# A change to a kernel

A Trainium2 kernel in raw Bass. Each change is traced through the code before it is run; then its result is given, and at the end why.

## The inputs

From the reference program:

~~~python
kernel_name = 'mk_decoder_preln_d1_seqx_r4_d37e57'
~~~

The reference program's inputs, by name, type and shape:

~~~text
x: float32 [4, 1024, 256]
ctx_1024: float32 [4, 77, 256]
L0_attn_time_decay: float32 [64]
L0_attn_time_first: float32 [64]
L0_attn_W_key: float32 [64, 256]
L0_attn_W_value: float32 [64, 256]
L0_attn_W_output: float32 [256, 64]
L0_attn_W_shift: float32 [256, 256]
L0_attn_shift_gate: float32 [256]
L0_attn_ln_w: float32 [256]
L0_attn_ln_b: float32 [256]
L0_xattn_wq: float32 [256, 256]
L0_xattn_bq: float32 [256]
L0_xattn_wk: float32 [256, 256]
L0_xattn_bk: float32 [256]
L0_xattn_wv: float32 [256, 256]
L0_xattn_bv: float32 [256]
L0_xattn_wo: float32 [256, 256]
L0_xattn_bo: float32 [256]
L0_ffn_Wg: float32 [16, 256]
L0_ffn_bg: float32 [16]
L0_ffn_Wgu: float32 [16, 256, 512]
L0_ffn_bgu: float32 [16, 512]
L0_ffn_Wd: float32 [16, 256, 256]
L0_ffn_bd: float32 [16, 256]
~~~

## The kernel

This version passes the check below. Parts that the changes do not touch are left out, as marked.

~~~python
from contextlib import ExitStack
import concourse.bass as bass
from concourse import mybir
ALU = mybir.AluOpType
ACT = mybir.ActivationFunctionType
AX = mybir.AxisListType
F32 = mybir.dt.float32
F16 = mybir.dt.float16
I32 = mybir.dt.int32
U32 = mybir.dt.uint32
ds = bass.ds
P = 128
D = 256
DC = D // P
B, T, KEYS = 4, 1024, 77
NTOK = B * T
TILES = NTOK // P
TPB = T // P
SHIFT_TILES = TPB // 2
S = 64
# ... lines 21 to 28 stand in the diff
NEXP, TOPK, E = 16, 2, 256
F = 2 * E
CAP = NTOK + P
NSLOT = (TOPK * NTOK + NEXP * (P - 1)) // P
EARLY_GROUPS = GROUPS - 2
EARLY = (TOPK * EARLY_GROUPS * GTOK - NEXP * (P - 1)) // P
TAB1_STEPS, TAB2_STEPS = 19, 26
XS_ROWS = NEXP * CAP + P
ROW = D + 2
# ... lines 38 to 46 left out
IN = 4
# ... lines 48 to 54 left out
C_WSH = _cols(DC * D)
# ... lines 56 to 60 left out
C_WQ = _cols(DC * D)
# ... lines 62 to 67 left out
Q_WK, Q_WV, Q_BV, Q_CTX = 0, DC * D, 2 * DC * D, 2 * DC * D + D
Q_ALL = Q_CTX + DC * B * KEYS
PW = 512
PIECES = 3
NPIECE = NEXP * PIECES
A_PIECES = 2 * PIECES
# ... lines 74 to 76 left out
W_DOWN, LOW = 2 * 2 * PW, PW
WEX = 2 * PIECES * PW
def build_decoder(nc, x, cst, kvc, wexp, bexp, out):
    xs_rows = nc.dram_tensor("xs_rows", (XS_ROWS, ROW), F32, kind="Internal").ap()
# ... lines 81 to 83 left out
    with ctx:
        def sb(name, shape, dt):
            return ctx.enter_context(nc.sbuf_tensor(name, shape, dt))
        def sem(name):
            return ctx.enter_context(nc.semaphore(name))
        X = sb("X", [P, TILES, D], F32)
# ... lines 90 to 101 stand in the diff
        ON16 = sb("ON16", [P, P], F16)
        BEX = sb("BEX", [P, F + E], F16)
# ... lines 104 to 106 left out
        ECAP = sb("ECAP", [P, NEXP], F32)
        RW = sb("RW", [P, TOPK, TILES], F32)
# ... lines 109 to 115 stand in the diff
        def tiles(v):
            return v.rearrange("p (k d) -> p k d", k=16)
        def turned(v):
            return v.rearrange("p (c t) -> p c t", c=DC)
        def halves(v):
# ... lines 121 to 142 stand in the diff
        META = old(0, IN * 2).rearrange("p (b w) -> p b w", b=IN)
        OHT = old(8, P // 2, F16)
        TAB = old(72, 2 * P, I32)
# ... lines 146 to 148 left out
        DIAG = old(350, P // 2, F16)
        EXB = old(414, P)
        def free(at, n, dt=F32):
# ... lines 152 to 156 left out
        CW = free(578, 13 * NEXP).rearrange("p (a e) -> p a e", e=NEXP)
# ... lines 158 to 163 left out
        KVC = spare(NEXP - 2, 2)
# ... lines 165 to 167 left out
        SCR = spare(7, 1)[:, F + E:]
# ... lines 169 to 172 left out
        XN = [tiles(ar(0, 16 * D)), tiles(w2[:, 0:16 * D])]
        XNT = [turned(ar(4096, 16 * D)), turned(w2[:, 16 * D:])]
        XST = [halves(ar(4096, 16 * D)), halves(w2[:, 16 * D:])]
        RS = sb("RS", [P, 2, 2, 16], F32)
        MVQ = sb("MVQ", [P, TILES, 2], F32)
        RSQ = sb("RSQ", [P, 2, TILES], F32)
        STAT3 = sb("STAT3", [P, GT, 6], F32)
# ... lines 180 to 187 stand in the diff
        IF = sb("IF", [P, GT, TOPK], F32)
        MS = sb("MS", [P, TOPK, GT, NEXP], F32)
        MS16 = sb("MS16", [P, GT, NEXP], F16)
        TOKF = sb("TOKF", [P, TILES], F32)
        SLF = sb("SLF", [P, TOPK, GT], F32)
        SLOT = sb("SLOT", [P, 2, TOPK, GT], I32)
# ... lines 194 to 200 stand in the diff
        WK = [WA, WB]
        MXB = MXP[:, :].rearrange("p (b n) -> p b n", b=2)
# ... lines 203 to 218 stand in the diff
            w_split""".split()
        names += """a_stat a_aggr a_rs a_nrm a_turn a_ev a_sh a_xg a_xs a_stat2 a_aggr2 a_rs2 a_kv a_tanh a_exp
            a_wkv a_scan a_out a_x1 stq vaq rsq_r root_s""".split()
        names += """xq_r t_mm xqT_r q_mm qh_r ql_r mx_mm mx_r mh_s mh_r mt_mm mT_r sc_mm exp_r pv_mm rec_s at_r
# ... lines 223 to 231 left out
        XTIN = [s[f"xts{i}"] for i in range(IN)]
        YSC = [s[f"ysc{i}"] for i in range(IN)]
        XIN = [s[f"xin{i}"] for i in range(4)]
        WIN = [s["w_in0"], s["w_in1"]]
# ... lines 236 to 242 left out
        def pad(eng, half, i):
            r = eng.value_load(RUNI[0:1, half * NEXP // 2 + i:half * NEXP // 2 + i + 1], min_val=0, max_val=XS_ROWS - P)
            eng.dma_start(xs_rows[ds(r, P), :], PAD).then_inc(s[f"pads{half}"], 16)
        @block.sync
        def _(sp):
# ... lines 248 to 250 left out
            sp.dma_start(CST[:, :], cst).then_inc(s["cst_in"], 16)
# ... lines 252 to 254 left out
            sp.dma_start(KVC[:, 0:Q_ALL], kvc).then_inc(s["kvc_in"], 16)
            sp.dma_start(BRAW[0:2 * NEXP, 0:F + E], bexp).then_inc(s["bex_in"], 16)
            def wload(e, q, h):
                if not (isinstance(h, int) and h == 0):
                    sp.wait_ge(WIN[q], 16 * h)
                sp.dma_start(w_words[:, ds(e * (PIECES * PW), PIECES * PW)].rearrange("p (n w) -> p n w", w=PW),
                             wexp[ds(e * PIECES, PIECES)].rearrange("n p w -> p n w")).then_inc(WIN[q], 16)
# ... lines 262 to 264 left out
            sp.wait_ge(s["v_sb"], B)
            for b in range(B):
                for m in range(DC):
                    sp.dma_start(v_flat[b, m].rearrange("(h k) e -> k h e", k=KEYS),
                                 VSB[:, b, m * P:(m + 1) * P].rearrange("p (h e) -> p h e", h=HG))\
                        .then_inc(s["v_out"], 16)
            sp.wait_ge(s["v_out"], 16 * B * DC)
            def vload(b, first=False):
                if not first:
# ... lines 274 to 286 stand in the diff
                wload(h * 2 + 1, 1, h)
            with sp.Fori(1, B) as b:
# ... lines 289 to 292 left out
            xs_halves = xs_rows.bitcast(F16)
            def load(n, q, first=False):
                row = sp.value_load(TAB[0:1, ds(P + n, 1)], min_val=0, max_val=XS_ROWS - P)
# ... lines 296 to 302 stand in the diff
                if n == EARLY - NEXP // 2 - 1:
                    sp.wait_ge(s["c_tab"], 1)
                    sp.wait_ge(s["pad_r"], 2)
                    sp.dma_start(xs_rows[NEXP * CAP:XS_ROWS, :], PAD).then_inc(s["pads0"], 16)
                if EARLY - NEXP // 2 - 1 <= n < EARLY - 1:
                    pad(sp, 0, n - (EARLY - NEXP // 2 - 1))
            sp.wait_ge(s["pads0"], 16 * (NEXP // 2 + 1))
            sp.wait_ge(s["pads1"], 16 * (NEXP // 2))
# ... lines 311 to 333 left out
        def _(pool):
            n1 = [0]
            def c1(ins):
                n1[0] += 1
                ins.then_inc(s["consts1"], 1)
            def sel(v, op, base, pattern, cm, fill=0.0):
                pool.wait_ge(s["consts1"], n1[0])
# ... lines 341 to 345 left out
            pool.wait_ge(s["consts1"], n1[0])
# ... lines 347 to 357 left out
                step(3, pool.tensor_tensor(rs[:, 1], rs[:, 0], mv[:, :, 0], ALU.mult))
                return pool.tensor_scalar(rs[:, 1], rs[:, 1], -1.0, 0.0, ALU.mult, ALU.add)
# ... lines 360 to 370 stand in the diff
            c1(pool.iota(TOK[:, :], [[P, TILES]], base=0, channel_multiplier=1))
            pool.wait_ge(s["consts1"], n1[0])
            c1(pool.tensor_scalar(TOKF[:, :], TOK[:, :], float(TOPK), 0.0, ALU.mult, ALU.add))
            c1(pool.iota(SCR[:, 700:700 + NEXP].bitcast(I32), [[1, NEXP]], base=0, channel_multiplier=0))
            pool.wait_ge(s["consts1"], n1[0])
            c1(pool.tensor_copy(IOTA[:, :], SCR[:, 700:700 + NEXP].bitcast(I32)))
            pool.wait_ge(s["consts1"], n1[0])
            c1(pool.tensor_scalar(ECAP[:, :], IOTA[:, :], float(CAP), 0.0, ALU.mult, ALU.add))
            pool.wait_ge(s["consts1"], n1[0])
# ... lines 380 to 390 left out
            def roots_2(p):
                for h in range(2):
                    u = 2 * p + h
                    pool.wait_ge(s["a_aggr2"], u + 1)
                    root(MVA[:, p, 8 * h:8 * h + 8], RS[:, p, :, 8 * h:8 * h + 8], 4 + u).then_inc(s["a_rs2"], 1)
# ... lines 396 to 398 left out
            def split(n, q):
                pool.wait_ge(s["w_hi"], n + 1).then_inc(s["pool_past"], 1)
                w = W16[:, ds(n, 1), :, :].rearrange("p a v w -> p (a v) w")
                pool.tensor_tensor(w[:, 1], STG[:, q], w[:, 0], ALU.subtract).then_inc(s["w_split"], 1)
            roots_2(1)
            def kcur(b, bp):
                if not (isinstance(b, int) and b < 2):
                    pool.wait_ge(s["sc_mm"], (b - 1) * (4 * NCH))
                for m in range(DC):
# ... lines 408 to 423 stand in the diff
                pool.wait_ge(s["vaq"], stage)
                root(MVQ[:, at:at + n], RSQ[:, :, at:at + n], 8 + u).then_inc(s["rsq_r"], 1)
# ... lines 426 to 428 left out
            for n in range(A_PIECES):
                split(n, n % 2)
            def add_bo(g):
                pool.wait_ge(s["xq_r"], 4 * g + 4)
                for j in range(GT):
                    xt = X[:, ds(g * GT + j, 1), :].rearrange("p a d -> p (a d)")
                    ins = pool.tensor_tensor(xt, xt, CST[:, C_BO:C_BO + D], ALU.add)
# ... lines 436 to 439 left out
            def low_rows(g, par):
                pool.wait_ge(s["hi_r"], g + 1)
                for j in range(GT):
                    hl = RB[:, par, j, 0:D].bitcast(F16).rearrange("p (v d) -> p v d", v=2)
                    ins = pool.tensor_tensor(hl[:, 1], X3[:, j, :], hl[:, 0], ALU.subtract)
                ins.then_inc(s["lo_r"], 1)
            def scatter(g, par, j0=0, j1=GT):
# ... lines 447 to 449 left out
                for j in range(j0, j1):
                    for k in range(TOPK):
                        pool.indirect_dma_start(
                            xs_rows, bass.IndirectOffsetOnAxis(ap=SLOT[:, par, k, j:j + 1], axis=0),
                            RB[:, par, j, :], None, bounds_check=XS_ROWS - 1, oob_is_err=True)\
                            .then_inc(SCT[par], 16)
# ... lines 456 to 509 left out
        def _(act):
# ... lines 511 to 515 left out
            def whi(n, q, e_sem, loaded):
                act.wait_ge(e_sem, loaded).then_inc(s["act_past"], 1)
                if not (isinstance(n, int) and n < 2):
                    act.wait_ge(s["w_split"], n - 1).then_inc(s["act_past"], 1)
                act.activation(STG[:, q], w_words[:, ds(n * PW, PW)], ACT.Copy, scale=WSC).then_inc(s["w_scaled"], 1)
                act.wait_ge(s["w_scaled"], n + 1).then_inc(s["act_past"], 1)
                act.activation(W16[:, ds(n, 1), 0, :].rearrange("p a w -> p (a w)"), STG[:, q], ACT.Copy)\
                    .then_inc(s["w_hi"], 1)
# ... lines 524 to 541 left out
            def stage_2(p, h):
                act.wait_ge(s["a_rs2"], 2 * p + h + 1)
# ... lines 544 to 550 left out
            def wkv_exp(w):
# ... lines 552 to 556 left out
                act.activation(TW, TW, ACT.Exp, scale=SMALL[:, 4:5], bias=SMALL[:, 4:5]).then_inc(s["a_exp"], 1)
# ... lines 558 to 572 left out
            def norm_q(g, j, first=False):
                if j == 0:
                    if not first:
                        act.wait_ge(s["t_mm"], 2 * g).then_inc(s["act_past"], 1)
                    if not isinstance(g, int) or g >= 3:
                        act.wait_ge(s["lo_r"], g - 2).then_inc(s["act_past"], 1)
                        act.wait_ge(s["t3_mm"], 2 * (g - 2)).then_inc(s["act_past"], 1)
                act.activation(XQ[:, j, :], X[:, ds(g * GT + j, 1), :].rearrange("p a d -> p (a d)"), ACT.Identity,
                               scale=RSQ[:, 0, ds(g * GT + j, 1)], bias=RSQ[:, 1, ds(g * GT + j, 1)])\
                    .then_inc(s["xq_r"], 1)
# ... lines 583 to 588 left out
            def evac_q(g, par, banks=WK):
                for m in range(DC):
                    act.wait_ge(s["q_mm"], 2 * g + m + 1)
                    act.activation(QH[:, par, m], banks[m][:, :], ACT.Identity, bias=CST[:, C_BQ + m:C_BQ + m + 1])\
                        .then_inc(s["qh_r"], 1)
            def evac_m(g):
                act.wait_ge(s["mt_mm"], g + 1)
                for h in range(2):
# ... lines 597 to 607 stand in the diff
                for j in range(GT):
                    act.activation(X3[:, j, :], X[:, ds(g * GT + j, 1), :].rearrange("p a d -> p (a d)"),
                                   ACT.Identity, scale=RS3[:, 0, j:j + 1], bias=RS3[:, 1, j:j + 1])\
                        .then_inc(s["xn3_r"], 1)
            def rows_hi(g, par, k):
                if not (isinstance(k, int) and k == 0):
                    act.wait_ge(SCT[par], k * (16 * TOPK * GT)).then_inc(s["act_past"], 1)
# ... lines 615 to 624 left out
            def pair_exp(g):
                act.wait_ge(s["rd_s"], g + 1)
                act.activation(RD[:, 1, :], RD[:, 0, :], ACT.Exp).then_inc(s["rd_e"], 1)
            def body(g, b, par, out=True, log=True, attn=True, nxt=True):
                first = isinstance(g, int) and g == 0
# ... lines 630 to 637 stand in the diff
                    for k in range(PIECES):
                        whi(g * (2 * PIECES) + (A_PIECES + k), k % 2, WIN[0], g * 16 + 32)
                if nxt:
                    evac_t(g + 1)
                if attn and not nxt:
                    for c in range(NCH):
                        exps(g, 1, c)
                if out:
                    norm_3(g - 1)
                    rows_hi(g - 1, 1 - par, b - 1 + par)
                if nxt:
                    evac_q(g + 1, 1 - par)
# ... lines 650 to 658 stand in the diff
                    evac_t3(g - 1)
            act.wait_ge(s["a_kv"], 2)
            act.wait_ge(s["rsq_r"], 1)
            for j in range(GT):
                norm_q(0, j, True)
            wkv_exp(3)
            evac_t(0, SC)
# ... lines 666 to 685 left out
            def c_y(n, k, t):
# ... lines 687 to 689 left out
                act.activation(CY[:, k], YP[k % 2][:, 0:D], ACT.Copy, scale=1.0 / YS).then_inc(s["cy_r"], 1)
# ... lines 691 to 733 left out
        def _(pe):
            def turn_a(u, p, k):
# ... lines 736 to 738 left out
                for c in range(DC):
                    mm = pe.transpose(TRA[u % 2][:, c * P:(c + 1) * P], XN[p][:, k, c * P:(c + 1) * P], ID32[:, :])
                mm.then_inc(s["a_turn"], 1)
            def shift(p, turns):
                for n, k in enumerate(ORDER):
# ... lines 744 to 747 left out
                    for c in range(DC):
                        mm = pe.matmul(SHA[n % 2][:, 0:D], XNT[p][:, c, o * P:(o + 1) * P], cst_w(C_WSH, D, c),
# ... lines 750 to 759 left out
            def project(p, h, turns=iter(())):
# ... lines 761 to 767 left out
                for kv in range(2):
                    for c in range(DC):
                        for bb in range(2):
                            mm = pe.matmul(KVA[w % 2][kv][S * bb:S * bb + S, :],
# ... lines 772 to 780 left out
            def output(p, h):
                pe.wait_ge(s["a_scan"], 2 * p + h + 1)
                for r in range(4):
# ... lines 784 to 787 left out
                    for q in range(2):
                        t0 = (2 * (r % 2) + q) * P
                        mm = pe.matmul(OUA[r % 2][:, q * D:(q + 1) * D], ST[S * bb:S * bb + S, h, t0:t0 + P],
# ... lines 791 to 797 left out
            for kv in range(2):
                for hh in range(2):
                    for c in range(DC):
                        mm = pe.matmul(WA[S * hh:S * hh + S, 400 + kv:401 + kv],
                                       CST[:, C_WKV + c * 2 * S + kv * S:C_WKV + c * 2 * S + kv * S + S],
                                       CST[:, C_LNB + c:C_LNB + c + 1], start=(c == 0), stop=(c == DC - 1))
            pe.wait_ge(s["kvc_in"], 16)
            for m in range(DC):
                for c in range(DC):
                    mm = pe.matmul(WK[m][:, 0:B * KEYS], KVC[:, Q_WK + c * D + m * P:Q_WK + c * D + (m + 1) * P],
                                   KVC[:, Q_CTX + c * B * KEYS:Q_CTX + (c + 1) * B * KEYS],
                                   start=(c == 0), stop=(c == DC - 1))
                mm.then_inc(s["k_mm"], 1)
            for b in range(B):
# ... lines 812 to 814 left out
                for c in range(DC):
                    at = Q_CTX + c * B * KEYS + b * KEYS
                    mm = pe.matmul(v[0:KEYS, 0:D], KVC[:, at:at + KEYS], KVC[:, Q_WV + c * D:Q_WV + (c + 1) * D],
                                   start=(c == 0), stop=(c == DC - 1))
                mm.then_inc(s["v_mm"], 1)
            shift(1, turns_2(0, (0, 1)))
            pe.wait_ge(s["kv_bias_ready"], 1)
            pe.wait_ge(s["v_sb"], B)
# ... lines 823 to 830 left out
            def turn(src, ready, g, mm_sem, banks=WK):
                for r in range(2):
                    pe.wait_ge(ready, 4 * g + 2 * (r + 1))
                    for j in range(2):
                        for c in range(DC):
                            at = (j * DC + c) * P
                            mm = pe.transpose(banks[r][:, at:at + P], src[:, 2 * r + j, c * P:(c + 1) * P], ID32[:, :])
                    mm.then_inc(mm_sem, 1)
# ... lines 839 to 844 left out
            def s1_q(g, banks=WK):
                pe.wait_ge(s["xqT_r"], 2 * g + 2)
                for m in range(DC):
                    for c in range(DC):
                        mm = pe.matmul(banks[m][:, :], CST[:, C_WQ + c * D + m * P:C_WQ + c * D + (m + 1) * P],
                                       XQT[:, c, :], start=(c == 0), stop=(c == DC - 1))
                    mm.then_inc(s["q_mm"], 1)
            def s1_max(g, par, b, bp):
                for u in range(16):
                    j, m, half = u // 4, u // 2 % 2, u % 2
                    if u == 0:
                        pe.wait_ge(s["qh_r"], 2 * g + 2)
# ... lines 857 to 889 stand in the diff
                if m == 0:
# ... lines 891 to 904 stand in the diff
                    pass
            def s2_out(g, banks=WK):
                pe.wait_ge(s["at_r"], 2 * g + 2)
                if isinstance(g, int) and g == 0:
                    pe.wait_ge(s["ql_r"], 4)
                elif banks is WK:
                    pe.wait_ge(s["x3T_r"], 2 * g)
                for j in range(GT):
                    for c in range(DC):
                        mm = pe.matmul(banks[j // 2][:, (j % 2) * D:(j % 2 + 1) * D], AT[:, c, j * P:(j + 1) * P],
                                       cst_w(C_WO, D, c), start=(c == 0), stop=(c == DC - 1))
                    if j % 2:
                        mm.then_inc(s["out_mm"], 1)
# ... lines 918 to 921 left out
            def s3_logits(g):
                pe.wait_ge(s["x3T_r"], 2 * g + 2)
                for j in range(GT):
                    for c in range(DC):
                        mm = pe.matmul(route(g)[0][:, j * NEXP:(j + 1) * NEXP], X3T[:, c, j * P:(j + 1) * P],
                                       cst_w(C_WG, NEXP, c), start=(c == 0), stop=(c == DC - 1))
                mm.then_inc(s["lg_mm"], 1)
# ... lines 929 to 933 left out
            def last_turn(r):
# ... lines 935 to 937 left out
                for j in range(2):
                    for c in range(DC):
                        at = (j * DC + c) * P
                        mm = pe.transpose(SC[1][:, at:at + P], X3[:, 2 * r + j, c * P:(c + 1) * P], ID32[:, :])
                mm.then_inc(s["t3_mm"], 1)
            def tables(steps, wide, rows, hot):
# ... lines 944 to 946 left out
                pe.transpose(rows[:, P:2 * P], CW[:, 0, 1:2], ID32[:, :]).then_inc(s["c_mm"], 1)
                pe.transpose(hot, CW[:, 8:10].rearrange("p a e -> p (a e)"), ID32[:, :]).then_inc(s["c_mm"], 1)
            def body(g, b, par, bp, b1, bp1, out=True, log=True, attn=True, nxt=True):
                if attn:
                    for c in range(NCH):
                        s2_scores(g, par, bp, 0, c)
# ... lines 953 to 958 stand in the diff
                if nxt:
                    s1_turn(g + 1)
# ... lines 961 to 964 left out
                if nxt:
                    s1_q(g + 1)
                if attn:
                    if log and nxt:
                        pe.wait_ge(s["run_s"], 5 * (g - 1))
# ... lines 970 to 975 stand in the diff
                if nxt:
                    s1_mt(g + 1)
                if out:
                    s3_turn(g - 1, nxt)
            s1_turn(0, SC)
            output(1, 0)
            s1_q(0, SC)
            output(1, 1)
# ... lines 984 to 996 stand in the diff
            body(GROUPS - 1, B - 1, 1, 1, None, None, nxt=False)
            pe.wait_ge(s["c_cp"], 2)
# ... lines 999 to 1001 left out
            def w_at(e, at, n):
                return w_experts[:, ds(e, 1), at:at + n].rearrange("p a w -> p (a w)")
            def expert(n):
                return pe.value_load(TAB[0:1, ds(n, 1)], min_val=0, max_val=NEXP - 1)
            def selector(n):
                return OHT[:, ds(n, 1)].broadcast_to([P, P])
            def c_gu(n, k, t, e):
                q = k % 2
# ... lines 1010 to 1019 stand in the diff
                pe.wait_ge(s["cgd_r"], n + 1)
                for c in range(DC):
                    mm = pe.transpose(GTP[q][:, c * P:(c + 1) * P], CGD[:, q, c * P:(c + 1) * P], ID32[:, :])
                mm.then_inc(s["ctg_mm"], 1)
            def c_down(n, q, e):
                if not isinstance(n, int) or n >= 2:
# ... lines 1026 to 1031 left out
                for c in range(DC):
                    mm = pe.matmul(YP[q][:, 0:D], GL[:, q, c], w_at(e, W_DOWN + c * E, E), start=False,
                                   stop=(c == DC - 1))
                mm.then_inc(s["cd_mm"], 1)
# ... lines 1036 to 1082 left out
        def _(dve):
# ... lines 1084 to 1107 left out
            def biases():
                dve.wait_ge(s["bex_in"], 16)
# ... lines 1110 to 1114 left out
                dve.tensor_scalar(br[:, F:F + E], br[:, F:F + E], YS / ONE, None, ALU.mult).then_inc(s["bex_s"], 1)
# ... lines 1116 to 1118 left out
                dve.tensor_tensor(br, br, bx, ALU.subtract).then_inc(s["bex_s"], 1)
                dve.wait_ge(s["consts_ready"], 1)
                mhi, mlo = SMALL[0:2 * NEXP, 8:9], SMALL[0:2 * NEXP, 9:10]
                dve.tensor_copy(mhi, MK[0:2 * NEXP, 0:1])
                dve.tensor_copy(mlo, MK[0:2 * NEXP, 1:2]).then_inc(s["bex_s"], 1)
                dve.wait_ge(s["bex_s"], 4)
                dve.tensor_scalar(br, br, mlo, None, ALU.mult).then_inc(s["bex_s"], 1)
                dve.wait_ge(s["bex_s"], 5)
# ... lines 1127 to 1142 stand in the diff
                    dve.wait_ge(XIN[2 * p + q], 16)
                    for k in range(8 * q, 8 * q + 8):
                        ins = dve.bn_stats(STAT[:, p, k, :], X[:, 16 * p + k, :])
# ... lines 1146 to 1231 left out
            def s1_ql(g, par, banks=WK):
                for m in range(DC):
                    dve.wait_ge(s["qh_r"], 2 * g + m + 1)
                    dve.scalar_tensor_tensor(out=QL[:, par, m], in0=banks[m][:, :], scalar=CST[:, C_BQ + m:C_BQ + m + 1],
                                             in1=QH[:, par, m], op0=ALU.add, op1=ALU.subtract).then_inc(s["ql_r"], 1)
            def s1_max(g):
                for u in range(16):
# ... lines 1239 to 1252 stand in the diff
                dve.reciprocal(AT[:, m], DEN[:, :]).then_inc(s["rec_s"], 1)
                dve.wait_ge(s["rec_s"], 2 * g + (m + 1))
                dve.tensor_tensor(AT[:, m], AT[:, m], NUM[:, :], ALU.mult).then_inc(s["at_r"], 1)
            def s2_x2(g, banks=WK):
                for r in range(2):
# ... lines 1258 to 1261 left out
                    dve.tensor_tensor(xt, xt, banks[r][:, :], ALU.add).then_inc(s["x2_r"], 1)
# ... lines 1263 to 1273 left out
            def s3_logits(g, par, k):
# ... lines 1275 to 1284 left out
                dve.tensor_tensor(RD[:, 0, :], M8[:, :, 1], M8[:, :, 0], ALU.subtract).then_inc(s["rd_s"], 1)
# ... lines 1286 to 1291 left out
                for q in range(TOPK):
                    ins = dve.tensor_tensor(MS[:, q], IOTA[:, :].unsqueeze(1).broadcast_to([P, GT, NEXP]),
# ... lines 1294 to 1297 left out
                if not (isinstance(k, int) and k == 0):
                    dve.wait_ge(SCT[par], k * (16 * TOPK * GT))
                dve.tensor_copy(RB[:, par, :, D], TOKF[:, ds(g * GT, GT)])
                dve.tensor_copy(RB[:, par, :, D + 1], IF[:, :, 0])
            def s3_slots(g, par):
# ... lines 1303 to 1317 left out
                for q in range(TOPK):
                    ins = dve.tensor_tensor(MS[:, q], MS[:, q], LG[:, :, :], ALU.mult)
# ... lines 1320 to 1345 left out
            def places(first):
# ... lines 1347 to 1355 left out
                row = CW[:, 0, 1:2]
# ... lines 1357 to 1363 left out
            def copies(first, wide, rows, hot):
                n0, n1 = (0, EARLY) if first else (EARLY, P)
                at = 0 if first else 2
# ... lines 1367 to 1375 left out
                c0, c1 = (0, a1 - 2) if first else (a0 - 2, a1 - 2)
# ... lines 1377 to 1517 left out
def kernel(**inputs):
# ... lines 1519 to 1524 left out
    def rows(v):
# ... lines 1526 to 1528 left out
    def both(v):
# ... lines 1530 to 1559 left out
~~~

## The check

Each version is built for the chip and then run in the instruction-level simulator with its race detector on. The run must end, and the outputs must be finite and agree with the reference within bounds. A version can fail by a data race, a semaphore race, a deadlock, NaN or inf, wrong values, a read of memory that it has not written, or a refusal by the build. The simulator fills memory that was never written with NaN and refuses most reads of bytes that still belong to an earlier tile. The race detector takes semaphore waits and drains, with what follows from them, as order. Queue order serves between TensorE's matmuls and transposes, except in the row-tile case below; on another engine it does not order a compute instruction's write after an earlier compute instruction's read, whatever the distance. It also counts as data races, when nothing orders them, two engines on one PSUM bank and 32-partition quadrant, reads included; two matmuls from different row tiles of one tiling mode into one bank and quadrant; and two Pool instructions in which different Q7 cores both read or both write the same 16 partitions, the cores being counted from each operand's start partition. A wait on an engine's compute instruction covers its earlier compute instructions. Most reads of SBUF or PSUM bytes last written under another tensor's name are refused, padding included.

## Change 1, to the kernel above

~~~diff
--- before.py
+++ after.py
@@ -21,8 +21,11 @@
 HEADS, HD = 16, 16
 HG = 8
 GK = HG * KEYS
-NCH = -(-GK // P)
-LAST = GK - (NCH - 1) * P
+QH4 = HG // 2
+QK = QH4 * KEYS
+CH = 104
+NCH = -(-QK // CH)
+LAST = QK - (NCH - 1) * CH
 GT = 4
 GTOK = GT * P
 GROUPS = TILES // GT
@@ -90,12 +93,13 @@
         W16 = sb("W16", [P, NPIECE, 2, PW], F16)
         CST = sb("CST", [P, C_ALL], F32)
         KRAW = sb("KRAW", [P, 2, DC, B, KEYS], F16)
-        KCUR = sb("KCUR", [P, 2, DC, 2, HG, KEYS], F16)
-        VFLAT = sb("VFLAT", [P, DC, NCH, HD], F32)
-        VCUR = sb("VCUR", [P, DC, NCH, 2, 2, HD], F32)
+        KCUR = sb("KCUR", [P, 2, DC, 2, QH4, KEYS], F16)
+        VFLAT = sb("VFLAT", [P, DC, NCH, 2, HD], F32)
+        VCUR = sb("VCUR", [P, DC, NCH, 2, 2, 2 * HD], F32)
         MV = sb("MV", [P, NCH, 2, 2, HD], F32)
         MK = sb("MK", [P, HG], F16)
-        IND = sb("IND", [2 * HEADS, HEADS * KEYS], F16)
+        MQ = sb("MQ", [P, QH4], F16)
+        IND = sb("IND", [P, HEADS * KEYS], F16)
         ID32 = sb("ID32", [P, P], F32)
         ID16 = sb("ID16", [P, P], F16)
         UP16 = sb("UP16", [P, P], F16)
@@ -109,7 +113,7 @@
         HALF = sb("HALF", [P, TPB], F32)
         SMALL = sb("SMALL", [P, 16], F32)
         STG = sb("STG", [P, 2, PW], F32)
-        AR = sb("AR", [P, 9744], F32)
+        AR = sb("AR", [P, 10256], F32)
         def ar(at, n, dt=F32):
             v = AR[:, at:at + n]
             return v if dt == F32 else v.bitcast(dt)
@@ -121,22 +125,26 @@
             return v.rearrange("p (h c t) -> p h c t", h=2, c=DC)
         TW = ar(8192, GTOK)
         ST = ar(8704, 2 * GTOK).rearrange("p (h t) -> p h t", h=2)
-        PB = ar(0, NCH * GTOK).rearrange("p (n t) -> p n t", n=NCH)
-        XQ = ar(2560, GT * D).rearrange("p (k d) -> p k d", k=GT)
-        XQT = ar(3584, DC * GTOK).rearrange("p (c t) -> p c t", c=DC)
+        PB = ar(0, NCH * 2 * GTOK).rearrange("p (n r t) -> p n r t", n=NCH, r=2)
+        XQ = ar(3072, GT * D).rearrange("p (k d) -> p k d", k=GT)
+        XQT = ar(4096, DC * GTOK).rearrange("p (c t) -> p c t", c=DC)
         X3, X3T = XQ, XQT
-        QH = ar(4608, DC * GTOK, F16).rearrange("p (b c t) -> p b c t", b=2, c=DC)
-        QL = ar(5632, DC * GTOK, F16).rearrange("p (b c t) -> p b c t", b=2, c=DC)
-        AT = ar(6656, DC * GTOK).rearrange("p (c t) -> p c t", c=DC)
-        RB = ar(7680, 2 * GT * ROW).rearrange("p (b k w) -> p b k w", b=2, k=GT)
-        XTS = KCUR[:, 0].rearrange("p m v h k -> p (m v h k)")[:, 0:IN * 2 * D].rearrange("p (b v t) -> p b v t", b=IN, v=4)
+        QH = ar(5120, DC * GTOK, F16).rearrange("p (b c t) -> p b c t", b=2, c=DC)
+        QL = ar(6144, DC * GTOK, F16).rearrange("p (b c t) -> p b c t", b=2, c=DC)
+        AT = ar(7168, DC * GTOK).rearrange("p (c t) -> p c t", c=DC)
+        RB = ar(8192, 2 * GT * ROW).rearrange("p (b k w) -> p b k w", b=2, k=GT)
+        def pair(v):
+            v = v[:, 0:IN * D].rearrange("p (b v t) -> p b v t", b=2, v=4)
+            return [v[:, 0], v[:, 1]]
+        XTS = pair(KCUR[:, 0].rearrange("p m v h k -> p (m v h k)")) + \
+            pair(KRAW[:, :, :, :, :].rearrange("p v m b k -> p (v m b k)"))
         CG = ar(0, 2 * E).rearrange("p (b e) -> p b e", b=2)
         CT = ar(512, 2 * E).rearrange("p (b e) -> p b e", b=2)
         CU = ar(1024, 2 * E).rearrange("p (b e) -> p b e", b=2)
-        CGD = ar(4608, 2 * E).rearrange("p (b e) -> p b e", b=2)
-        GH = ar(5120, E, F16).rearrange("p (b c t) -> p b c t", b=2, c=DC)
-        GL = ar(5376, E, F16).rearrange("p (b c t) -> p b c t", b=2, c=DC)
-        CY = ar(5632, IN * D).rearrange("p (b e) -> p b e", b=IN)
+        CGD = ar(5120, 2 * E).rearrange("p (b e) -> p b e", b=2)
+        GH = ar(5632, E, F16).rearrange("p (b c t) -> p b c t", b=2, c=DC)
+        GL = ar(5888, E, F16).rearrange("p (b c t) -> p b c t", b=2, c=DC)
+        CY = ar(6144, IN * D).rearrange("p (b e) -> p b e", b=IN)
         def old(at, n, dt=F32):
             v = CST[:, at:at + n]
             return v if dt == F32 else v.bitcast(dt)
@@ -180,8 +188,8 @@
         MVA3 = sb("MVA3", [P, GT, 2], F32)
         RS3 = sb("RS3", [P, 2, GT], F32)
         MX = sb("MX", [P, GT, HEADS], F32)
-        MH = sb("MH", [P, GT, 2 * HEADS], F16)
-        MT = sb("MT", [2 * HEADS, GTOK], F16)
+        MH = sb("MH", [P, GT, 4, 2 * HEADS], F16)
+        MT = sb("MT", [P, GTOK], F16)
         LG = sb("LG", [P, GT, NEXP], F32)
         M8 = sb("M8", [P, GT, 8], F32)
         I8 = sb("I8", [P, GT, 8], U32)
@@ -194,7 +202,8 @@
         RD = sb("RD", [P, 3, GT], F32)
         def bank(i, n=1):
             return ctx.enter_context(nc.psum_tensor(f"bank{i}", [P, n * 512], F32))
-        SC = [bank(0), bank(1)]
+        SCP = bank(0, 2)
+        SC = [SCP[:, 0:512], SCP[:, 512:1024]]
         MXP = bank(2, 2)
         NUM, DEN = bank(4), bank(5)
         WA, WB = bank(6), bank(7)
@@ -203,16 +212,20 @@
         TRA, SHA, OUA = [SC[0], SC[1]], [MXB[:, 0], MXB[:, 1]], [WA, WB]
         KVA = [[NUM[:, :], DEN[:, :]], [MXB[:, 0], MXB[:, 1]]]
         LGP, UPP, ONP = MXB[:, 0, 320:384], MXB[:, 0, 384:448], MXB[:, 1, 384:448]
-        MTP = [MXB[0:2 * HEADS, h, 320:448].bitcast(F16) for h in range(2)]
+        MTP = [MXB[:, h, 320:448].bitcast(F16) for h in range(2)]
         def route(g):
             if isinstance(g, int) and g >= EARLY_GROUPS:
                 return [SC[0][:, a:a + GT * NEXP] for a in (0, 64, 128)]
             return [LGP, UPP, ONP]
+        def score_banks(m, c):
+            return [MXB[:, 0], MXB[:, 1]] if (m, c) == (0, 1) else SC
+        def score_pair(m, c):
+            return MXP[:, :] if (m, c) == (0, 1) else SCP[:, :]
         GUP, GTP, YP = [MXB[:, 0], MXB[:, 1]], [NUM, DEN], [WA, WB]
         def cst_w(c0, n, c):
             return CST[:, c0 + c * n:c0 + (c + 1) * n]
         names = []
-        names += """cst_in kvc_in bex_in xin0 xin1 xin2 xin3 w_in0 w_in1 v_out v_in sct0 sct1 pads0 pads1 rin0 rin1 rin2 rin3 xts0 xts1 xts2 xts3
+        names += """cst_in kvc_in bex_in ind_in xin0 xin1 xin2 xin3 w_in0 w_in1 v_out v_in sct0 sct1 pads0 pads1 rin0 rin1 rin2 rin3 xts0 xts1 xts2 xts3
             ysc0 ysc1 ysc2 ysc3 y_in0 y_in1 y_in2 y_in3 y_in4 y_in5 y_in6 y_in7 out_done""".split()
         names += """consts1 consts_ready ind_ready small_ready gate_tanh etf_exp wsh_ready wsh_done wkv_ready
             kv_bias_ready k_mm k_hi k_tmp k_ready kcur_r v_mm v_sb vcur_r bex_s bex_ready w_scaled w_hi
@@ -274,13 +287,16 @@
                     sp.wait_ge(s["vcur_r"], b)
                 for m in range(DC):
                     v = v_flat[ds(b, 1), m].rearrange("a n e -> (a n) e")
-                    sp.dma_start(VFLAT[:, m, 0:NCH - 1, :],
-                                 v[0:(NCH - 1) * P, :].rearrange("(n p) e -> p n e", p=P)).then_inc(s["v_in"], 16)
-                    sp.dma_start(VFLAT[0:LAST, m, NCH - 1, :], v[(NCH - 1) * P:GK, :]).then_inc(s["v_in"], 16)
+                    for r in range(2):
+                        a, z = r * QK, r * QK + (NCH - 1) * CH
+                        sp.dma_start(VFLAT[0:CH, m, 0:NCH - 1, r, :],
+                                     v[a:z, :].rearrange("(n p) e -> p n e", p=CH)).then_inc(s["v_in"], 16)
+                        sp.dma_start(VFLAT[0:LAST, m, NCH - 1, r, :], v[z:a + QK, :]).then_inc(s["v_in"], 16)
             vload(0, True)
+            sp.wait_ge(s["ind_ready"], 1)
+            sp.dma_start(IND[2 * P // 4:3 * P // 4, :], IND[0:P // 4, :]).then_inc(s["ind_in"], 16)
             sp.wait_ge(s["a_kv"], 4)
             sp.wait_ge(s["vaq"], 3)
-            sp.wait_ge(s["ind_ready"], 1)
             sp.wait_ge(s["bex_ready"], 1)
             with sp.Fori(3, NEXP // 2) as h:
                 wload(h * 2, 0, h)
@@ -296,7 +312,7 @@
                 if not first:
                     sp.wait_ge(s["cgu_mm"], n - (IN - 1))
                     sp.wait_ge(s["nix_r"], n - (IN - 1))
-                sp.dma_start_transpose(XTS[:, q], xs_halves[ds(row, P), 0:2 * D]).then_inc(XTIN[q], 16)
+                sp.dma_start_transpose(XTS[q], xs_halves[ds(row, P), 0:2 * D]).then_inc(XTIN[q], 16)
                 sp.dma_start(META[:, q, :], xs_rows[ds(row, P), D:ROW]).then_inc(RINS[q], 16)
             for n in range(EARLY):
                 load(n, n % IN, n < IN)
@@ -360,11 +376,14 @@
             c1(pool.memset(MK[:, :], 1.0))
             sel(MK[:, :], ALU.is_ge, 0, [[-HD, HG]], 1)
             sel(MK[:, :], ALU.is_ge, HD - 1, [[HD, HG]], -1)
+            pool.wait_ge(s["consts1"], n1[0])
+            c1(pool.tensor_tensor(MQ[:, :], MK[:, 0:QH4], MK[:, QH4:HG], ALU.add))
             c1(pool.memset(MV[:, :, :, :, :].rearrange("p a b c d -> p (a b c d)"), 1.0))
             for v in range(2):
-                pat = [[P - 2 * KEYS, NCH], [-KEYS, 2], [0, HD]]
+                pat = [[CH - 2 * KEYS, NCH], [-KEYS, 2], [0, HD]]
                 sel(MV[:, :, v], ALU.is_ge, 2 * KEYS * v, pat, 1)
                 sel(MV[:, :, v], ALU.is_ge, (KEYS - 1) - 2 * KEYS * v, [[-a, n] for a, n in pat], -1)
+            c1(pool.memset(MH[:, :, :, :].rearrange("p j a h -> p (j a h)"), 0.0))
             c1(pool.memset(ON16[:, :], 1.0))
             c1(pool.memset(UP16[:, :], 1.0))
             sel(UP16[:, :], ALU.is_gt, 0, [[1, P]], -1)
@@ -408,16 +427,18 @@
                     for v in range(2):
                         ins = pool.tensor_tensor(
                             KCUR[:, ds(bp, 1), m, v].rearrange("p a h k -> p (a h) k"),
-                            KRAW[:, v, m, ds(b, 1), :].broadcast_to([P, HG, KEYS]),
-                            MK[:, :].unsqueeze(2).broadcast_to([P, HG, KEYS]), ALU.mult)
+                            KRAW[:, v, m, ds(b, 1), :].broadcast_to([P, QH4, KEYS]),
+                            MQ[:, :].unsqueeze(2).broadcast_to([P, QH4, KEYS]), ALU.mult)
                 ins.then_inc(s["kcur_r"], 1)
-            ind2 = SCR[0:2 * HEADS, 0:HEADS * KEYS // 2].bitcast(F16)
-            for v, base in ((IND[:, :], 0), (ind2, KEYS * HEADS)):
+            ind1, ind2 = IND[0:2 * HEADS, :], SCR[0:2 * HEADS, 0:HEADS * KEYS // 2].bitcast(F16)
+            c1(pool.memset(IND[2 * HEADS:4 * HEADS, :], 0.0))
+            c1(pool.memset(IND[6 * HEADS:8 * HEADS, :], 0.0))
+            for v, base in ((ind1, 0), (ind2, KEYS * HEADS)):
                 c1(pool.memset(v, 1.0))
                 sel(v, ALU.is_ge, base, [[1, HEADS * KEYS]], -KEYS)
                 sel(v, ALU.is_ge, (KEYS - 1) - base, [[-1, HEADS * KEYS]], KEYS)
             pool.wait_ge(s["consts1"], n1[0])
-            pool.tensor_tensor(IND[:, :], IND[:, :], ind2, ALU.add).then_inc(s["ind_ready"], 1)
+            pool.tensor_tensor(ind1, ind1, ind2, ALU.add).then_inc(s["ind_ready"], 1)
             pool.wait_ge(s["k_ready"], DC)
             kcur(0, 0)
             def root_q(u, at, n, stage):
@@ -597,11 +618,11 @@
                     ins = act.activation(MT[:, h * 2 * P:(h + 1) * 2 * P], MTP[h], ACT.Copy)
                 ins.then_inc(s["mT_r"], 1)
             def exps(g, m, c, first=False):
-                rows = P if c < NCH - 1 else LAST
+                rows = CH if c < NCH - 1 else LAST
                 act.wait_ge(s["sc_mm"], g * (2 * NCH) + (m * NCH + c + 1))
                 if c == 0 and not first:
                     act.wait_ge(s["pv_mm"], 2 * g + m)
-                act.activation(PB[0:rows, c, :], SC[(m * NCH + c) % 2][0:rows, :], ACT.Exp)\
+                act.activation(PB[0:rows, c].rearrange("p r t -> p (r t)"), score_pair(m, c)[0:rows, :], ACT.Exp)\
                     .then_inc(s["exp_r"], 1)
             def norm_3(g):
                 act.wait_ge(s["rs3_r"], g + 1)
@@ -630,8 +651,10 @@
                 if attn:
                     for c in range(NCH):
                         exps(g, 0, c, first)
-                        if nxt and c < GT:
+                        if nxt:
                             norm_q(g + 1, c)
+                    if nxt:
+                        norm_q(g + 1, GT - 1)
                 if log:
                     pair_exp(g - 2)
                 if attn and nxt:
@@ -650,9 +673,8 @@
                 if attn and nxt:
                     for c in range(NCH):
                         exps(g, 1, c)
-                        if c >= NCH - PIECES:
-                            k = c + 2 * PIECES - NCH
-                            whi(g * (2 * PIECES) + (A_PIECES + k), k % 2, WIN[1], g * 16 + 32)
+                    for k in range(PIECES, 2 * PIECES):
+                        whi(g * (2 * PIECES) + (A_PIECES + k), k % 2, WIN[1], g * 16 + 32)
                 if nxt:
                     evac_m(g + 1)
                 if out:
@@ -857,33 +879,43 @@
                         pe.wait_ge(s["kcur_r"], b + 1)
                     if not (isinstance(g, int) and g == 0 and u < 2):
                         pe.wait_ge(s["mx_r"], 16 * g + (u - 1))
-                    pe.matmul(MXB[:, half, 0:GK // 2], QH[:, par, m, j * P:(j + 1) * P],
-                              KCUR[:, ds(bp, 1), m, 0, 4 * half:4 * half + 4].rearrange("p a h k -> p (a h k)"),
+                    a, z = half * (P // 2), (half + 1) * (P // 2)
+                    pe.matmul(MXB[:, half, 0:QK], QH[a:z, par, m, j * P:(j + 1) * P],
+                              KCUR[a:z, bp, m, 0].rearrange("p h k -> p (h k)"),
                               start=True, stop=True).then_inc(s["mx_mm"], 1)
                     yield
             def s1_mt(g):
                 pe.wait_ge(s["mh_r"], g + 1)
                 for j in range(GT):
-                    mm = pe.transpose(MTP[j // 2][:, j % 2 * P:(j % 2 + 1) * P], MH[:, j, :], ID16[:, :])
+                    mm = pe.transpose(MTP[j // 2][:, j % 2 * P:(j % 2 + 1) * P],
+                                      MH[:, j].rearrange("p a h -> p (a h)"), ID16[:, :])
                 mm.then_inc(s["mt_mm"], 1)
             def s2_scores(g, par, bp, m, c, units=iter(())):
                 if m == 0 and c == 0:
                     pe.wait_ge(s["mT_r"], g + 1)
                     pe.wait_ge(s["ql_r"], 2 * g + 2)
-                rows = P if c < NCH - 1 else LAST
-                if not (isinstance(g, int) and g == 0 and m == 0 and c < 2):
-                    pe.wait_ge(s["exp_r"], g * (2 * NCH) + (m * NCH + c - 1))
-                o = SC[(m * NCH + c) % 2][0:rows, :]
-                kk = KCUR[:, ds(bp, 1), m].rearrange("p a v h k -> p (a v) (h k)")
-                kh, kl = kk[:, 0, c * P:c * P + rows], kk[:, 1, c * P:c * P + rows]
-                ind = IND[:, m * GK + c * P:m * GK + c * P + rows]
-                pe.matmul(o, ind, MT[:, :], start=True, stop=False)
+                rows = CH if c < NCH - 1 else LAST
+                if (m, c) == (0, 2):
+                    pe.wait_ge(s["exp_r"], g * (2 * NCH) + 1)
+                elif m == 1 and c:
+                    pe.wait_ge(s["exp_r"], g * (2 * NCH) + NCH + c)
+                banks = score_banks(m, c)
+                kk = KCUR[:, bp, m].rearrange("p v h k -> p v (h k)")
+                half = [slice(0, P // 2), slice(P // 2, P)]
+                at = slice(c * CH, c * CH + rows)
+                for r, h in enumerate(half):
+                    i0 = m * GK + r * QK + c * CH
+                    pe.matmul(banks[r][0:rows, :], IND[h, i0:i0 + rows], MT[h, :], start=True, stop=False)
                 next(units, None)
-                pe.matmul(o, kh, QL[:, par, m], start=False, stop=False)
+                for r, h in enumerate(half):
+                    pe.matmul(banks[r][0:rows, :], kk[h, 0, at], QL[h, par, m], start=False, stop=False)
                 next(units, None)
-                pe.matmul(o, kl, QH[:, par, m], start=False, stop=False)
+                for r, h in enumerate(half):
+                    pe.matmul(banks[r][0:rows, :], kk[h, 1, at], QH[h, par, m], start=False, stop=False)
                 next(units, None)
-                pe.matmul(o, kh, QH[:, par, m], start=False, stop=True).then_inc(s["sc_mm"], 1)
+                for r, h in enumerate(half):
+                    mm = pe.matmul(banks[r][0:rows, :], kk[h, 0, at], QH[h, par, m], start=False, stop=True)
+                mm.then_inc(s["sc_mm"], 1)
                 next(units, None)
             def s2_pv(g, b, m, units=iter(())):
                 pe.wait_ge(s["exp_r"], g * (2 * NCH) + (m + 1) * NCH)
@@ -891,14 +923,16 @@
                     pe.wait_ge(s["vcur_r"], b + 1)
                 if not (isinstance(g, int) and g == 0 and m == 0):
                     pe.wait_ge(s["at_r"], 2 * g + m)
-                for o, w in ((NUM, VCUR[:, m]), (DEN, MV)):
+                for o in (NUM, DEN):
                     for v in range(2):
                         for j in range(4):
-                            rows = P if j + v < NCH - 1 else LAST
-                            mm = pe.matmul(o[32 * j:32 * j + 32, :],
-                                           w[0:rows, j + v, v].rearrange("p a e -> p (a e)"),
-                                           PB[0:rows, j + v, :], start=(v == 0), stop=(v == 1))
+                            r, c = j // 2, j % 2 + v
+                            rows = CH if c < NCH - 1 else LAST
+                            w = VCUR[0:rows, m, c, r, v] if o is NUM else MV[0:rows, c, v].rearrange("p a e -> p (a e)")
+                            mm = pe.matmul(o[32 * j:32 * j + 32, :], w, PB[0:rows, c, r, :],
+                                           start=(v == 0), stop=(v == 1))
                         if (o, v) != (DEN, 1):
+                            next(units, None)
                             next(units, None)
                 mm.then_inc(s["pv_mm"], 1)
                 for _ in units:
@@ -953,6 +987,7 @@
                 if log:
                     if not nxt:
                         pe.wait_ge(s["run_s"], 5 * (g - 2))
+                    pe.wait_ge(s["exp_r"], g * (2 * NCH) + 2)
                     s3_logits(g - 2)
                 if out:
                     s2_out(g - 1)
@@ -970,6 +1005,8 @@
                     units = s1_max(g + 1, 1 - par, b1, bp1) if nxt else iter(())
                     for c in range(NCH):
                         s2_scores(g, par, bp, 1, c, units if c >= 1 else iter(()))
+                        if c != 1:
+                            next(units, None)
                     if not nxt:
                         tables(TAB1_STEPS, MXB[:, 0, 0:P], MXB[0:1, 1, 0:2 * P], MXB[0:2 * NEXP, 0, P:2 * P])
                     s2_pv(g, b, 1, units)
@@ -984,13 +1021,13 @@
             pe.wait_ge(s["a_x1"], 16)
             pe.wait_ge(s["a_wkv"], 4)
             pe.wait_ge(s["consts_ready"], 1)
-            pe.wait_ge(s["ind_ready"], 1)
+            pe.wait_ge(s["ind_in"], 16)
             for _ in s1_max(0, 0, 0, 0):
                 pass
             s1_mt(0)
             body(0, 0, 0, 0, 0, 0, False, False)
             body(1, 0, 1, 0, 1, 1, log=False)
-            with pe.Fori(1, B - 1) as b:
+            for b in range(1, B - 1):
                 body(b * 2, b, 0, b % 2, b, b % 2)
                 body(b * 2 + 1, b, 1, b % 2, b + 1, (b + 1) % 2)
             body(GROUPS - 2, B - 1, 0, 1, B - 1, 1)
@@ -1010,10 +1047,10 @@
                 pe.wait_ge(XTIN[k], 16 * (t + 1))
                 pe.matmul(GUP[q], selector(n), BEX[:, 0:F], start=True, stop=False)
                 for c in range(DC):
-                    pe.matmul(GUP[q], XTS[:, k, c], w_at(e, c * 2 * PW + LOW, F), start=False, stop=False)
-                    pe.matmul(GUP[q], XTS[:, k, c], w_at(e, c * 2 * PW, F), start=False, stop=False)
+                    pe.matmul(GUP[q], XTS[k][:, c], w_at(e, c * 2 * PW + LOW, F), start=False, stop=False)
+                    pe.matmul(GUP[q], XTS[k][:, c], w_at(e, c * 2 * PW, F), start=False, stop=False)
                 for c in range(DC):
-                    mm = pe.matmul(GUP[q], XTS[:, k, 2 + c], w_at(e, c * 2 * PW, F), start=False,
+                    mm = pe.matmul(GUP[q], XTS[k][:, 2 + c], w_at(e, c * 2 * PW, F), start=False,
                                    stop=(c == DC - 1))
                 mm.then_inc(s["cgu_mm"], 1)
             def c_tg(n, q):
@@ -1127,16 +1164,15 @@
                 dve.scalar_tensor_tensor(out=bx, in0=bx, scalar=mhi, in1=br, op0=ALU.mult,
                                          op1=ALU.add).then_inc(s["bex_ready"], 1)
             def vcur(b):
-                dve.wait_ge(s["v_in"], (b + 1) * (32 * DC))
+                dve.wait_ge(s["v_in"], (b + 1) * (64 * DC))
                 for m in range(DC):
-                    for n in range(2):
-                        rows, c0, c1 = (P, 0, NCH - 1) if n == 0 else (LAST, NCH - 1, NCH)
-                        vf = VFLAT[0:rows, m, c0:c1, :]
-                        nn = c1 - c0
+                    for c in range(NCH):
+                        rows = CH if c < NCH - 1 else LAST
                         ins = dve.tensor_tensor(
-                            VCUR[0:rows, m, c0:c1].rearrange("p n v a e -> p n (v a) e"),
-                            vf.unsqueeze(2).broadcast_to([rows, nn, 4, HD]),
-                            MV[0:rows, c0:c1].rearrange("p n v a e -> p n (v a) e"), ALU.mult)
+                            VCUR[0:rows, m, c].rearrange("p r v (a e) -> p r (v a) e", a=2),
+                            VFLAT[0:rows, m, c].unsqueeze(2).broadcast_to([rows, 2, 4, HD]),
+                            MV[0:rows, c].rearrange("p v a e -> p (v a) e").unsqueeze(1).broadcast_to([rows, 2, 4, HD]),
+                            ALU.mult)
                 ins.then_inc(s["vcur_r"], 1)
             def stats_1(p):
                 for q in range(2):
@@ -1239,14 +1275,15 @@
                     j, m, half = u // 4, u // 2 % 2, u % 2
                     dve.wait_ge(s["mx_mm"], 16 * g + (u + 1))
                     dve.tensor_reduce(MX[:, j, m * HG + 4 * half:m * HG + 4 * half + 4],
-                                      MXB[:, half, 0:GK // 2].rearrange("p (h k) -> p h k", k=KEYS),
+                                      MXB[:, half, 0:QK].rearrange("p (h k) -> p h k", k=KEYS),
                                       AX.X, ALU.max).then_inc(s["mx_r"], 1)
             def s1_mh(g):
                 dve.wait_ge(s["mx_r"], 16 * g + 16)
-                dve.tensor_scalar(MH[:, :, 0:HEADS], MX[:, :, :], -1.0, None, ALU.mult).then_inc(s["mh_s"], 1)
+                both = MX[:, :, :].unsqueeze(2).broadcast_to([P, GT, 2, HEADS])
+                dve.tensor_scalar(MH[:, :, 0::2, 0:HEADS], both, -1.0, None, ALU.mult).then_inc(s["mh_s"], 1)
                 dve.wait_ge(s["mh_s"], g + 1)
-                dve.scalar_tensor_tensor(out=MH[:, :, HEADS:2 * HEADS], in0=MX[:, :, :], scalar=-1.0,
-                                         in1=MH[:, :, 0:HEADS], op0=ALU.mult, op1=ALU.subtract)\
+                dve.scalar_tensor_tensor(out=MH[:, :, 0::2, HEADS:2 * HEADS], in0=both, scalar=-1.0,
+                                         in1=MH[:, :, 0::2, 0:HEADS], op0=ALU.mult, op1=ALU.subtract)\
                     .then_inc(s["mh_r"], 1)
             def s2_attn(g, m):
                 dve.wait_ge(s["pv_mm"], 2 * g + (m + 1))
~~~

### Trace

1. The hunks in order.
- Constants: QH4=4, QK=308, CH=104, NCH 5→3, LAST 104→100.
- Tiles: KCUR halves, VFLAT and VCUR gain a half index r, MQ is new, IND grows to 128 partitions, AR to 10256 words.
- AR views shift; XTS is split over KCUR[:,0] and KRAW.
- MH and MT grow to 128 rows after the transpose; SC becomes two halves of one two-bank tensor.
- MTP covers all partitions; `score_banks`, `score_pair` and `ind_in` are new.
- SP: four VFLAT DMAs per m, and a DMA of IND rows 0..31 to 64..95.
- Pool: MQ, MV pattern, MH memset, KCUR with MQ, two memsets of upper IND rows.
- ACT: one exp over two banks; norm_q and whi move.
- PE: scores and maxima on 64-row halves, new waits, pv indices, unrolled b loop.
- DVE: vcur, max width, MH doubled.

2. Space. KCUR −4928 B, AR +2048, MH +768, VCUR +512, VFLAT +128, MV −512, MQ +8: net −1976 B. Total use falls. AR views: PB 0..3072, XQ to 4096, XQT to 5120, QH to 6144, QL to 7168, AT to 8192, RB 2064 words to 10256. They fit exactly. TW/ST (8192..9728) meet RB only, as before.

3. Does MQ place heads correctly? MK[p,h] is 1 for 16h ≤ p < 16h+16; MQ adds h and h+4, so partitions 0..63 carry heads 0..3 and 64..127 carry 4..7. `QH[a:z...]` against `KCUR[a:z, bp, m, 0]` gives 308 columns for each four heads, which `tensor_reduce` reads as 4×77. The added `pool.wait_ge(s["consts1"], n1[0])` orders MK before MQ. Closed.

4. MV and pv. MV[p,c,v,a] is 1 for head 2(c−v)+a at key 104c+p. Pair j%2=0 spans keys 0..153 (chunks 0,1); pair 1 spans 154..307 (chunks 1,2). `c = j % 2 + v` picks these, and r=j//2 picks the quad. VCUR[m,c,r,v] multiplies VFLAT of the same c,r. Rows are 104,104,100, all written by exp. The values are right.

5. v_in: 2·2·2=8 DMAs per batch, 128 = 64·DC. It matches `(b + 1) * (64 * DC)`.

6. Bias rows. The MH transpose gives rows 32a+h; a=0 and 2 hold hi/lo maxima, a=1 and 3 the zero memset. IND holds the indicator at 0..31 and by DMA at 64..95, and zeros at 32..63 and 96..127. PE waits `ind_in` 16; the DMA waits `ind_ready`, whose Pool instruction follows `consts1` waits covering both memsets. Index i0 = m·616 + r·308 + 104c, the last end being 1232. No unwritten read. The consts_ready increment that should cover the MH memset is in left-out lines.

7. Row tiles. Could two row tiles meet in one bank? In scores r=0 goes to SC[0] or MXB 0, r=1 to SC[1] or MXB 1; in s1_max half 0 goes to MXB 0 and half 1 to MXB 1. Each bank sees one half only. Full-row matmuls into those banks (logits, MTP, turns) are separated by semaphores: mT_r, run_s, exp_r.

8. Score reuse, g=3: (0,0) SC; (0,1) MXB; (0,2) waits exp_r 19, the exp of (0,0); (1,1) waits 22; (1,2) waits 23. (1,0) has no wait of its own and needs exp_r 21, which s2_pv(g,b,0) supplies; its call is in left-out lines. MXB in (0,1): routing of g−3 is finished through the previous body's `run_s` wait 5(g−2), and the new `exp_r` g·6+2 wait keeps logits(g−2) off MXB until ACT has read it. Body 7 has run_s 25 from body 6. The order holds.

9. Could that new wait deadlock? The exp of (0,1) stands behind norm_q(g+1,0), which needs lo_r g−1 and t3_mm 2(g−1). Both come from body g−1's low_rows and s3_turn, not from logits(g−2) on PE. Closed. Units: scores take 1+4+5, pv takes 6, total 16.

10. The exp reads `score_pair(m, c)[0:rows, :]`, 1024 words over two banks. The Skill's page on advanced engine details and errata allows one instruction to read several PSUM banks. Output PB[c] is 1024 contiguous words. Legal.

11. XTS: 1024 of 1232 fp16 in each of KCUR[:,0] and KRAW. KRAW spans 2464 B = 77·32, so its 32-byte alignment matches KCUR's. kcur(3) precedes the group 6 maxima through kcur_r, and the tables come later. Same tensor names. Closed.

12. Pool memsets. The new instructions are `c1(pool.memset(IND[2 * HEADS:4 * HEADS, :], 0.0))` and `IND[6 * HEADS:8 * HEADS, :]`, with start partitions 32 and 96. Their neighbour in the queue: `roots_2(1)` runs just before; the lines between are definitions and views only. Its final instruction is the root's last `tensor_scalar` on RS, start partition 0, 128 partitions, incrementing a_rs2. Pool waits on nothing after it. Do different cores write one block of 16? Counted from the start partition, the root's core 2 writes partitions 32..47, and the memset's core 0 writes 32..47. Likewise core 3 against core 1 on 48..63, and core 6 against core 0 on 96..111. The Skill's GPSIMD page says consecutive Pool instructions are no barrier between Q7 cores, so queue position does not order them. Is it closed by a `consts1` wait? The first such wait is inside `sel`, after both memsets. In the old code `IND[:, :]` had 32 partitions from 0, so its cores agreed with the root's.

13. After the memsets: the memset of IND rows 0..31 shares no partitions with them, and `sel` waits for all. So the exposure is only toward the preceding root. The bytes differ (RS against IND), but the check counts partitions and includes read against read, so it does not rest on shared bytes.

14. Remaining: the DVE MH write uses three free dims, stride 64 elements over a; vcur has three too. The Python-int b loop calls `route` with g ≤ 3 inside it, so LGP is kept.

15. Ranking. Arithmetic, banks and counts trace clean. The fault met first is the unordered pair on Pool: the last root write and the first upper-IND memset, the same 16 partitions under different cores, with no wait on any schedule. The remaining doubt is whether the detector also asks for common bytes. The forecast is a data race.

Verdict before the run: it fails with a data race (chance of passing: 36 in 100).

### Result

The version was refused by the build.

~~~text
AssertionError: scalar_tensor_tensor: in0 lowers to [[64, 128], [16, 4], [0, 2], [1, 16]], which has 3 free dimensions of more than one element; the compiler back end takes at most two besides the partition dimension (contiguous dimensions merge: slice or rearrange the operand so that they do, or issue one scalar_tensor_tensor per outer index) (the compiler back end: "ScalarTensorTensor instruction requires 2D or 3D inputs")
  line 1594, in kernel: build_decoder(nc, *args)
  line 1119, in build_decoder: @block.vector
  line 1467, in _: s1_mh(0)
  line 1285, in s1_mh: dve.scalar_tensor_tensor(out=MH[:, :, 0::2, HEADS:2 * HEADS], in0=both, scalar=-1.0,
~~~

## Trying a fix

The message refuses `in0` of a `scalar_tensor_tensor`: 128 partitions at step 64, then free dimensions [16, 4], [0, 2] and [1, 16]. These come from `both`: `MX[:, :, :]` has GT = 4 rows of HEADS = 16, and the change's `unsqueeze(2).broadcast_to([P, GT, 2, HEADS])` puts a zero step between them, so nothing merges. The instruction takes at most two free dimensions. Its `out` and `in1`, `MH[:, :, 0::2, ...]`, have the same slip: steps 128, 64 and 1 with counts 4, 2 and 16. Step 14 saw these three dimensions on the MH write but took them as no fault. The repair needs one call per copy, a = 0 and a = 2, each with at most two free dimensions, and one `mh_r` increment per group, on the second call. The `tensor_scalar` before it got past the build and stays. `vcur` uses `tensor_tensor`, whose old form already had three free dimensions.

~~~diff
--- before.py
+++ after.py
@@ -1283,7 +1283,8 @@
                 dve.tensor_scalar(MH[:, :, 0::2, 0:HEADS], both, -1.0, None, ALU.mult).then_inc(s["mh_s"], 1)
                 dve.wait_ge(s["mh_s"], g + 1)
-                dve.scalar_tensor_tensor(out=MH[:, :, 0::2, HEADS:2 * HEADS], in0=both, scalar=-1.0,
-                                         in1=MH[:, :, 0::2, 0:HEADS], op0=ALU.mult, op1=ALU.subtract)\
-                    .then_inc(s["mh_r"], 1)
+                for a in (0, 2):
+                    ins = dve.scalar_tensor_tensor(out=MH[:, :, a, HEADS:2 * HEADS], in0=MX[:, :, :], scalar=-1.0,
+                                                   in1=MH[:, :, a, 0:HEADS], op0=ALU.mult, op1=ALU.subtract)
+                ins.then_inc(s["mh_r"], 1)
             def s2_attn(g, m):
                 dve.wait_ge(s["pv_mm"], 2 * g + (m + 1))
~~~

Each call now has free dimensions 4 and 16 at most, so this refusal goes. Both calls follow the `mh_s` wait and write separate columns, and `mh_r` still rises by one per group, after both copies. No space is added. The first fault may hide the one of step 12: the memset of IND rows 32..63 follows the root's full-partition write on Pool with no wait, under other Q7 cores. That makes a pass less likely than a data race. Chance of passing: 27 in 100.

The patched version failed with a data race.

~~~text
RaceCondition: Serialization hazard (Pool instruction with Q7 core 2 writing SBUF partitions 32-47 then Pool instruction with Q7 core 0 writing SBUF partitions 32-47): the earlier instruction is Pool instruction #92 and engine Pool is only synchronized with Pool instructions through #91 when the current instruction issues; two Q7 cores both reading, or both writing, the same 16 SBUF partitions at the same time can corrupt data and hang the Pool engine (seen on trn2 hardware). Make the Pool engine wait for the earlier instruction's completion before it issues the current one.
Earlier instruction:
[cut]
~~~

### A second try, on top of the first

The first fault is gone: the build passes, and a fault it hid now shows, the one step 12 named. Pool instruction #92, on core 2, and a later one, on core 0, both write partitions 32-47, and Pool is synchronized only through #91. The text is cut before it names the instructions. Core 0 reaches partition 32 only from a start at 32, as in the change's `pool.memset(IND[2 * HEADS:4 * HEADS, :], 0.0)`. The write ahead of it is likely the last one of `roots_2(1)`, from partition 0, and `consts1` is first waited on inside `sel`, after both memsets. Pool has to wait for that write. `roots_2` adds one to `a_rs2` per root, with `u + 1` up to 4, so a wait for 4 before the first memset covers the root for both memsets, the one from 96 included.

~~~diff
--- before.py
+++ after.py
@@ -432,4 +432,5 @@
                 ins.then_inc(s["kcur_r"], 1)
             ind1, ind2 = IND[0:2 * HEADS, :], SCR[0:2 * HEADS, 0:HEADS * KEYS // 2].bitcast(F16)
+            pool.wait_ge(s["a_rs2"], 4)
             c1(pool.memset(IND[2 * HEADS:4 * HEADS, :], 0.0))
             c1(pool.memset(IND[6 * HEADS:8 * HEADS, :], 0.0))
~~~

The wait holds both upper memsets until the last root has completed, so no two cores write one block together. The two memsets and the one from partition 0 cover separate partitions, and `sel` waits for all. No deadlock should follow, as Pool issued all four increments earlier, if the left-out lines call `roots_2(0)`, as `stage_2` suggests. The run stopped early, so the row-tile scores, the overlaid views and the values are still untested. Chance of passing: 62 in 100.

The patched version passed the check.

The run confirms both repairs together: the refusal went in the first try, and the second patch cures the race. The first try was wrong that `out` and `in1` had the same slip: their steps 128 and 64 with counts 4 and 2 merge into one dimension of 8 at step 64, so each had two free dimensions and only `in0` had three. It was not run on a chip. That `roots_2(0)` raises `a_rs2` twice was guessed from left-out lines. Placing both memsets after the `sel` loop, before its closing `consts1` wait, would also serve by the printed lines.

## Why change 1 failed

Two rules decide the case. `scalar_tensor_tensor` takes at most two free dimensions of more than one element after contiguous ones merge; this comes from the build's message. Before the change, `in0` was plain `MX[:, :, :]`, one merged run, and `MH[:, :, 0:HEADS]` had two free dimensions. The refusal came at `s1_mh(0)`, before any simulation. The `tensor_scalar` with three free dimensions stands in the patched version, so this limit is that of the instruction type.

The second rule comes from the check and the first try's run. Two Pool instructions in which different Q7 cores both read or both write the same 16 partitions need a wait between them, even where the bytes differ. Cores are counted from the operand's start partition. Before the change, `IND[:, :]` covered 32 partitions from 0, so its memset used the same cores as the root. The wait on `a_rs2` now orders the root before both upper memsets.

On a chip. The build refuses this version, so no program exists and nothing reaches a chip.

The trace in hindsight. Step 14 went wrong. It says "the DVE MH write uses three free dims, stride 64 elements over a; vcur has three too" and stops there, without merging the dimensions or asking what each instruction type accepts. The MH write merges to two free dimensions; the operand with three is `both`, whose zero step keeps it from merging, and the step does not look at it. The added `in0=both` beside the removed `in0=MX[:, :, :]` showed the operand growing from one merged run to three dimensions, which called for a legality check per instruction. Step 15's forecast of a data race named the wrong first failure, since a build refusal precedes any race.

Step 12's rule holds. Once the refusal was repaired, the run reported cores 2 and 0 writing partitions 32-47, as that step had traced. This also answers step 15's doubt whether the detector asks for common bytes: RS and the upper IND rows share none. The patched version passed with the `a_rs2` wait and with no wait between the two upper memsets, whose partitions are separate. The sums of step 2 recount correctly to −1976 bytes.

To carry over. When a change inserts a broadcast or stepped dimension into an operand of `scalar_tensor_tensor`, write out the lowered steps and counts after merging and check that at most two free dimensions remain. A form that `tensor_scalar` or `tensor_tensor` accepts does not show that this instruction accepts it. When a new Pool instruction starts at another partition than an earlier one that Pool has not yet waited for, count the Q7 cores from each start and put a wait between them where different cores both read or both write one block of 16.
